# A change to a kernel

A Trainium2 kernel in raw Bass. Each change is traced through the code before it is run; then its result is given, and at the end why.

## The inputs

From the reference program:

~~~python
kernel_name = 'mk_cond_resid_d1_seqx_r2_324d77'
_drawn_inputs = setup_inputs
def setup_inputs(seed: int=0):
    np.random.seed(seed)
    _w = jnp.asarray
    def _rec_inputs():
        import jax
        import jax.numpy as jnp
        _rk = jax.random.key(seed)
        x = 7.22e-05 + 1 * jax.random.normal(jax.random.fold_in(_rk, 1), (16, 512, 1024), jnp.float32)
        _lenS = 512 - jax.random.randint(jax.random.fold_in(_rk, 7), (16,), 0, max(1, 512 // 4) + 1, jnp.int32)
        _lenS2 = 512 - jax.random.randint(jax.random.fold_in(_rk, 8), (16,), 0, max(1, 512 // 4) + 1, jnp.int32)
        cond_2048 = jax.random.bernoulli(jax.random.fold_in(_rk, 11), 0.5063, (16, 1024)).astype(jnp.float32)
        return (x, cond_2048)
    x, cond_2048 = _rec_inputs()
    def _L0_cond_setup():
        import jax, jax.numpy as jnp
        import numpy as np
        NH = 8
        NEG = -1e+30
        key = jax.random.key(seed)
        k1, k2, k3, k4 = jax.random.split(key, 4)
        B, D, T = (4, 512, 1024)
        x = jax.random.normal(k1, (B, D, T), dtype=jnp.float32)
        mask = jax.random.randint(k2, (B, T), 0, 2).astype(jnp.float32)
        lim = float(np.sqrt(6.0 / (D + D)))
        Wq = jax.random.uniform(k3, (D, D), dtype=jnp.float32, minval=-lim, maxval=lim)
        Wo = jax.random.uniform(k4, (D, D), dtype=jnp.float32, minval=-lim, maxval=lim)
        return {'x': x, 'mask': mask, 'Wq': Wq, 'Wo': Wo}
    _L0_cond_all = _L0_cond_setup()
    _L0_cond_in = {k: v for k, v in _L0_cond_all.items() if k in ('Wq', 'Wo')}
    del _L0_cond_all
    return {'x': x, 'cond_2048': cond_2048, 'L0_cond_Wq': _L0_cond_in['Wq'], 'L0_cond_Wo': _L0_cond_in['Wo']}
def setup_inputs(seed=0):
    import zlib
    import numpy as np
    out = dict(_drawn_inputs(seed))
    spreads = {}
    factors = {}
    for name, (base, spread) in spreads.items():
        noise = np.random.default_rng([zlib.crc32(name.encode()), seed]).standard_normal(out[name].shape)
        drawn = base * np.exp(spread * noise) if base else spread * noise
        out[name] = jnp.asarray(drawn.astype(out[name].dtype))
    for name, factor in factors.items():
        out[name] = (out[name] * factor).astype(out[name].dtype)
    return out
~~~

## The kernel

This version passes the check below. Parts that the changes do not touch are left out, as marked.

~~~python
from contextlib import ExitStack
import concourse.bass as bass
from concourse import mybir
P = 128
F32 = mybir.dt.float32
F32R = mybir.dt.float32r
BF16 = mybir.dt.bfloat16
F16 = mybir.dt.float16
I32 = mybir.dt.int32
ALU = mybir.AluOpType
ACT = mybir.ActivationFunctionType
AX = mybir.AxisListType
HEADS = 8
DK = 64
PAIRS = HEADS // 2
NEG = -1e30
SLOTS = 4
OPA, OPB, OPY, OPX = range(4)
class Form:
    def __init__(self, name, NT, R, T, NP, NA, NC, keeps_q):
        self.name, self.NT, self.R, self.T = name, NT, R, T
        self.C = NT * R
        self.H = self.C // 2
        self.NTALL = -(-T // R)
        self.RL = T - R * (self.NTALL - 1)
        self.NTAIL = self.NTALL - NT
        self.NP, self.NA, self.NC = NP, NA, NC
        self.keeps_q = keeps_q
    def rows(self, k):
        return self.RL if k == self.NTALL - 1 else self.R
def misc_jobs(form, has_prev, has_next):
    NT = form.NT
    table = {(h, k): [] for h in range(HEADS) for k in range(NT)}
    outs, xts = out_steps(form), \
        [(3, 2), (3, 3), (3, 4), (3, 4), (4, 0)] if NT == 5 else \
        [(3, 4), (3, 4), (3, 5), (3, 5), (3, 6), (3, 6), (3, 7), (3, 7)]
    for h in range(HEADS):
        if h % 2 == 1 and (h < 7 or has_next):
            table[h, 0].append(("V", ((h + 1) // 2, 0)))
            table[h, 2].append(("V", ((h + 1) // 2, 1)))
        if h < 4 or has_next:
            table[h, 1 if h % 2 else 3].append(("proj", (h // 2 + 2, h % 2)))
        if h > 0 or has_prev:
            table[h, 2].append(("L", h - 1))
    if has_prev:
        for k, at in enumerate(outs):
            table[at].append(("out", k))
    if has_next:
        for k, at in enumerate(xts):
            table[at].append(("xT", k))
        table[5, 0].append(("xbar", 0))
        table[5, 4].append(("w", 0))
    for h in range(HEADS - 1 + has_next):
        table[h, 0].append(("mT", h + 1))
    for jobs in table.values():
        assert all(name not in TWO_PARTS for name, _ in jobs[:-2])
    return table
TWO_PARTS = ("proj", "out", "w")
LATE = ("proj", "out", "w", "mT")
def out_steps(form):
    return [(1, 0), (1, 3), (1, 4), (2, 0), (2, 1)] if form.NT == 5 else \
        [(0, 5), (0, 5), (0, 6), (0, 6), (0, 7), (0, 7), (1, 1), (1, 3)]
def pool_jobs(form, has_prev, has_next):
    NT, NTAIL = form.NT, form.NTAIL
    table = {(h, k): [] for h in range(HEADS) for k in range(NT)}
    steps = list(table)
    scatters = [steps[steps.index(at) + 2] for at in out_steps(form)]
    gathers = [max(steps[steps.index(at) + 2], (1, 4)) for at in scatters]
    if has_prev:
        for i, at in enumerate(scatters):
            table[at].append(("scatter", i))
    if has_next:
        for i in range(NTAIL):
            table[0, 1 + i].append(("gather", NT + i))
            table[6, 1 + i].append(("add_w", i))
            table[7, 1 + i].append(("scatter_tail", i))
        for i in range(NT):
            table[gathers[i]].append(("gather", i))
    return table
def vector_jobs(form, has_prev, has_next):
    table = {(h, k, a): [] for h in range(HEADS) for k in range(form.NT) for a in range(2)}
    for h in range(HEADS):
        if h > 0 or has_prev:
            for quarter, at in enumerate([(2, 1), (3, 0), (3, 1), (4, 0)]):
                table[(h, *at)].append(("reciprocal", quarter))
            table[h, 4, 1].append(("scale", 0))
        if h > 1 or has_prev:
            table[h, 0, 0].append(("scale", 1))
    if has_next:
        table[2, 4, 0].append(("masks", 0))
        table[3, 1, 1].append(("zero_masked", 0))
        steps = [at for at in table if at >= (3, 4, 0)]
        for i in range(1, form.NTALL):
            table[steps[i - 1]].append(("sum_tokens", i))
    return table
def front_jobs(form):
    return ([("xT", k, -1) for k in range(form.NT)] + [("xbar", 0, -1), ("w", 0, -1)]
            + [("proj", (g, half), 0) for g in range(2) for half in range(2)]
            + [("V", (0, 0), 0), ("V", (0, 1), 0), ("mT", 0, 0)])
def tail_jobs(form):
    return [("L", -1, 0)] + [("out", k, 0) for k in range(form.NT)]
def with_banks(form):
    def give(jobs, start, two_back):
        out = []
        for i, (name, arg, back) in enumerate(jobs):
            out.append((name, arg, (start + i) % 2, two_back[-2]))
            two_back = [two_back[-1], (name, arg, back)]
        return out, two_back
    def give_table(table, start, two_back):
        steps = list(table)
        flat, two_back = give([(*job, 0) for at in steps for job in table[at]], start, two_back)
        flat = iter(flat)
        return {at: [next(flat) for _ in table[at]] for at in steps}, two_back
    def one_later(two_back):
        return [(name, arg, back - 1) for name, arg, back in two_back]
    def count(table):
        return sum(map(len, table.values()))
    tables = [misc_jobs(form, False, True), misc_jobs(form, True, True), misc_jobs(form, True, False)]
    assert count(tables[1]) % 2 == 0
    front, end = give(front_jobs(form), 0, [None, None])
    at = len(front)
    first, end = give_table(tables[0], at, end)
    at += count(tables[0])
    mid, same_end = give_table(tables[1], at, one_later(end))
    assert same_end == end
    last, end = give_table(tables[2], at, one_later(end))
    tail, _ = give(tail_jobs(form), at + count(tables[2]), one_later(end))
    return front, first, mid, last, tail
def at_least(eng, sem, value):
    if not isinstance(value, int) or value > 0:
        eng.wait_ge(sem, value)
def wait_alone(eng, sem, value, passed):
    if not isinstance(value, int) or value > 0:
        eng.wait_ge(sem, value)
        eng.sem_inc(passed, 1)
def attention_kernel(nc, x_rows, mask_t, wq, wqT, woT, out_rows, B, T, D):
    KD = D // P
    TT = T // P
    forms = [Form("small", 5, 116, T, 4, 2, 2, True), Form("full", 8, 128, T, 2, 1, 1, False)]
    SCALE = float(DK) ** -0.5
    with ExitStack() as ctx:
        def sb(name, shape, dt, stack=ctx):
            return stack.enter_context(nc.sbuf_tensor(name, shape, dt))
        def psum(name, shape, dt):
            return ctx.enter_context(nc.psum_tensor(name, shape, dt))
        def sem(name):
            return ctx.enter_context(nc.semaphore(name))
        ST = [psum(f"scores{i}", [P, 512], F32) for i in range(3)]
        MX = [psum(f"max_scores{i}", [P, 512], F32) for i in range(2)]
        CT = psum("ctx_psum", [P, 512], F32)
        MB = [psum(f"misc{i}", [P, 512], F32) for i in range(2)]
        wqT_sb = sb("wqT_sb", [P, KD, D], F32)
        woT_sb = sb("woT_sb", [P, KD, D], F32)
        G = sb("G", [P, KD, D], F32)
        ident = sb("ident", [P, P], F32)
        identR = sb("identR", [P, P], F32R)
        ones64 = sb("ones64", [P, DK], F32)
        meanT = sb("meanT", [P, P], F32)
        n_all = sb("n_all", [P, B], F32)
        n_max = sb("n_max", [P, 1], F32)
        n_max_i = sb("n_max_i", [P, 1], I32)
        pos = sb("pos", [P, TT, B], F32)
        tokid = sb("tokid", [P, TT, B], F32)
        sems = {n: sem(n) for n in (
            "loaded mask_loaded consts_made iotas_made consts_cast mask_cast counted pos_step pos_done g_made g_kept "
            "place_step onehots_made perm_made idx_made jidx_made ops_cleared").split()}
        loaded, mask_loaded, consts_made, iotas_made, consts_cast, mask_cast, counted, pos_step, pos_done, g_made, \
            g_kept, place_step, onehots_made, perm_made, idx_made, jidx_made, ops_cleared = sems.values()
        s_ready, mx_ready, pv_done = sem("s_ready"), sem("mx_ready"), sem("pv_done")
        xT_ready, xbar_ready, w_ready = sem("xT_ready"), sem("xbar_ready"), sem("w_ready")
        proj_ready, v_ready, mT_ready = sem("proj_ready"), sem("v_ready"), sem("mT_ready")
        l_ready, out_ready = sem("l_ready"), sem("out_ready")
        exp_done, xT_kept, hi_done, v_kept = sem("exp_done"), sem("xT_kept"), sem("hi_done"), sem("v_kept")
        xbar_kept, w_kept, ct_kept, q_kept = sem("xbar_kept"), sem("w_kept"), sem("ct_kept"), sem("q_kept")
        mx_red, mcol_done, mrow_done, lo_done = sem("mx_red"), sem("mcol_done"), sem("mrow_done"), sem("lo_done")
        ctx_done, xv_done, xsum_step, mask_step = sem("ctx_done"), sem("xv_done"), sem("xsum_step"), sem("mask_step")
        out_step, out_done, rsum_done = sem("out_step"), sem("out_done"), sem("rsum_done")
        recip_step = sem("recip_step")
        pacc_step, idx_copied, tail_added = sem("pacc_step"), sem("idx_copied"), sem("tail_added")
        sp_passed, pool_passed = sem("sp_passed"), sem("pool_passed")
        dup = [sem(f"dup{i}") for i in range(SLOTS)]
        mrow_put = [sem(f"mrow_put{i}") for i in range(2)]
        gathered = [sem(f"gathered{i}") for i in range(TT)]
        scattered = [sem(f"scattered{i}") for i in range(TT)]
        gathered_tail, scattered_tail = sem("gathered_tail"), sem("scattered_tail")
        tensors = [{} for _ in forms]
        for f, t in zip(forms, tensors):
            def keep(name, shape, dt, stack=ctx, t=t, f=f):
                t[name] = sb(f"{f.name}_{name}", shape, dt, stack)
            keep("idx", [P, B, f.NTALL], I32)
            keep("jidx", [P, f.NTALL], F32)
            keep("idx_cur", [P, 2, f.NTALL], I32)
            keep("valid", [P, 2, f.NT], F32)
            keep("inv", [P, 2, f.NT], F32)
            keep("kbias", [P, 2, f.NT], F32)
        start = ExitStack()
        wq_sb = sb("wq_sb", [P, KD, D], F32, start)
        mask_f = sb("mask_f", [P, TT, B], F32, start)
        mask_b = sb("mask_b", [P, TT, B], BF16, start)
        tri = sb("tri", [P, P], BF16, start)
        ones_b = sb("ones_b", [P, P], BF16, start)
        cnt = sb("cnt", [P, TT, B], F32, start)
        behind = sb("behind", [P, TT, B], F32, start)
        tokid_i = sb("tokid_i", [P, TT, B], I32, start)
        start.close()
        for f, t in zip(forms, tensors):
            own = ExitStack()
            def keep(name, shape, dt, stack=own, t=t, f=f):
                t[name] = sb(f"{f.name}_{name}", shape, dt, stack)
            keep("xg", [P, 2, f.NTALL, D], F32)
            keep("xcT", [P, KD, f.C], F32)
            tables = ExitStack()
            t["jh"] = sb(f"{f.name}_jh", [P, TT, B], F32, tables)
            t["jl"] = sb(f"{f.name}_jl", [P, TT, B], F32, tables)
            t["tileno"] = sb(f"{f.name}_tileno", [P, f.NTALL], F32, tables)
            t["tileno_i"] = sb(f"{f.name}_tileno_i", [P, f.NTALL], I32, tables)
            t["rowno"] = sb(f"{f.name}_rowno", [P, f.R], F32, tables)
            t["rowno_i"] = sb(f"{f.name}_rowno_i", [P, f.R], I32, tables)
            t["jidx_i"] = sb(f"{f.name}_jidx_i", [P, f.NTALL], I32, tables)
# ... lines 220 to 245 left out
        plans = [with_banks(f) for f in forms]
        def run_batches(eng, form, plan, batch, tail):
            front, first, mid, last, tail_plan = plan
            batch(0, 0, first, False, True)
            batch(1, 1, mid, True, True)
            with eng.Fori(2, B - 2, 2) as b:
                batch(b, 0, mid, True, True)
                batch(b + 1, 1, mid, True, True)
            batch(B - 2, 0, mid, True, True)
            batch(B - 1, 1, last, True, False)
            tail(tail_plan)
        def either_form(eng, body):
            eng.wait_ge(pos_done, 2)
            n = eng.value_load(n_max_i[0:1, 0:1], min_val=0, max_val=T)
            with eng.If(n <= forms[0].C):
                body(forms[0], tensors[0], plans[0])
            with eng.Else():
                body(forms[1], tensors[1], plans[1])
        @block.sync
        def _(sp):
# ... lines 266 to 268 left out
            def body(f, t, plan):
                NT, R = f.NT, f.R
                def copy_operands(s, h):
                    slot, r0, stage = h % SLOTS, DK * (h % 2), (h // 2) % 2
                    hi = t["H"][r0:r0 + DK, stage, :]
                    lo = t["L"][r0:r0 + DK, stage, :]
                    wait_alone(sp, lo_done, s - h % 2 + 2, sp_passed)
                    wait_alone(sp, s_ready, 2 * NT * (s - SLOTS + 1), sp_passed)
                    for op, half, src in ((OPA, 0, hi), (OPA, 1, lo), (OPB, 0, hi), (OPB, 1, hi), (OPY, 0, hi),
                                          (OPX, 0, lo)):
                        sp.dma_start(t["ops"][DK * half:DK * half + DK, slot, op, :].bitcast(F32),
                                     src.bitcast(F32)).then_inc(dup[slot], 16)
                def put_max_row(s, h):
                    wait_alone(sp, mrow_done, s + 1, sp_passed)
                    sp.dma_start(t["ops"][DK:DK + 1, h % SLOTS, OPX, :].bitcast(F32).rearrange("o (k r) -> o k r", r=R),
                                 t["mrow"][:, h % 2, :].bitcast(F32)).then_inc(mrow_put[h % 2], 16)
# ... lines 285 to 288 left out
                put_max_row(0, 0)
                def batch(b, par, table, has_prev, has_next):
                    for h in range(HEADS):
                        s = HEADS * b + h
                        if h < HEADS - 1 or has_next:
                            put_max_row(s + 1, h + 1)
                        if h < HEADS - 3 or has_next:
                            copy_operands(s + 3, h + 3)
                run_batches(sp, f, plan, batch, lambda tail: None)
            either_form(sp, body)
        @block.gpsimd
        def _(pool):
# ... lines 301 to 311 left out
            def body(f, t, plan):
                NT, R, NTALL, NTAIL = f.NT, f.R, f.NTALL, f.NTAIL
# ... lines 314 to 318 left out
                def gather(b, par, k):
                    copies = NT + (1 if NTAIL else 0)
                    if k == NT:
                        at_least(pool, scattered_tail, 16 * NTAIL * (b - 1))
# ... lines 323 to 330 left out
                    nc.gpsimd.indirect_dma_start(
                        out=t["xg"][:r, par, k, :], out_offset=None, in_=x_rows,
                        in_offset=bass.IndirectOffsetOnAxis(ap=t["idx_cur"][:r, par, k:k + 1], axis=0),
                    ).then_inc(gathered[k] if k < NT else gathered_tail, 16)
                def scatter(par, k, done):
                    r = f.rows(k)
                    nc.gpsimd.indirect_dma_start(
                        out=out_rows, in_=t["xg"][:r, par, k, :], in_offset=None,
                        out_offset=bass.IndirectOffsetOnAxis(ap=t["idx_cur"][:r, par, k:k + 1], axis=0),
                    ).then_inc(done, 16)
                def add_w(b, par, i):
                    if i == 0:
                        at_least(pool, w_kept, b + 1)
                        at_least(pool, xsum_step, (NTALL - 1) * (b + 1))
                    r, xk = f.rows(NT + i), t["xg"][:, par, NT + i, :]
                    nc.gpsimd.tensor_tensor(xk[:r], xk[:r], t["w"][:r, par, :], ALU.add).then_inc(tail_added, 1)
                def scatter_tail(b, par, i):
                    if i == 0:
                        wait_alone(pool, tail_added, NTAIL * (b + 1), pool_passed)
                    scatter(par, NT + i, scattered_tail)
                def job(name, arg, b, par):
                    if name == "scatter":
                        wait_alone(pool, out_done, NT * (b - 1) + arg + 1, pool_passed)
                        scatter(1 - par, arg, scattered[arg])
                    elif name == "gather":
                        gather(b + 1, 1 - par, arg)
                    elif name == "add_w":
                        add_w(b + 1, 1 - par, arg)
                    elif name == "scatter_tail":
                        scatter_tail(b + 1, 1 - par, arg)
                def add_tile(s, h, k):
                    acc, p0 = t["Pacc"][:R, h % f.NA], (NT * h + k) % f.NP
                    if k == 1:
                        at_least(pool, l_ready, s - f.NA + 1)
                        other = t["Pt"][:R, (NT * h) % f.NP]
                    else:
                        pool.wait_ge(pacc_step, (NT - 1) * s + k - 1)
                        other = acc
                    pool.wait_ge(exp_done, 2 * (NT * s + k) + 2)
                    nc.gpsimd.tensor_tensor(acc, other, t["Pt"][:R, p0], ALU.add).then_inc(pacc_step, 1)
                for k in [*range(NT, NTALL), *range(NT)]:
                    gather(0, 0, k)
                for i in range(NTAIL):
                    add_w(0, 0, i)
                for i in range(NTAIL):
                    scatter_tail(0, 0, i)
                def batch(b, par, table, has_prev, has_next):
                    jobs = pool_jobs(f, has_prev, has_next)
                    for h in range(HEADS):
                        for k in range(NT):
                            if k > 0:
                                add_tile(HEADS * b + h, h, k)
                            for name, arg in jobs[h, k]:
                                job(name, arg, b, par)
                def tail(jobs):
                    for i in range(NT):
                        pool.wait_ge(out_done, NT * (B - 1) + i + 1)
                        scatter((B - 1) % 2, i, scattered[i])
                    for i in range(NT):
                        pool.wait_ge(scattered[i], 16 * B)
                    at_least(pool, scattered_tail, 16 * NTAIL * B)
# ... lines 392 to 394 left out
        def _(act):
# ... lines 396 to 398 left out
            def body(f, t, plan):
                NT, R, C, H = f.NT, f.R, f.C, f.H
                def job(name, arg, bank, b, par):
                    if name == "xT":
                        act.wait_ge(xT_ready, NT * (b + 1) + arg + 1)
                        at_least(act, proj_ready, 2 * PAIRS * (b + 1))
                        nc.scalar.copy(t["xcT"][:, :, R * arg:R * arg + R],
                                       MB[bank][:, 0:KD * R].rearrange("p (c r) -> p c r", c=KD)).then_inc(xT_kept, 1)
                    elif name == "xbar":
                        act.wait_ge(xbar_ready, b + 2)
                        at_least(act, w_ready, b + 1)
                        nc.scalar.copy(t["xbarT"][:].rearrange("p k n -> p (k n)"), MB[bank][:, 0:KD * P]).then_inc(xbar_kept, 1)
                    elif name == "w":
                        act.wait_ge(w_ready, b + 2)
                        at_least(act, out_done, NT * b)
                        at_least(act, tail_added, f.NTAIL * b)
                        nc.scalar.copy(t["w"][:, 1 - par, :], MB[bank][:, 0:D]).then_inc(w_kept, 1)
                    elif name == "proj":
                        g, half = arg
                        p = PAIRS * b + g
                        act.wait_ge(proj_ready, 2 * p + half + 1)
                        at_least(act, lo_done, 2 * p - 2)
                        at_least(act, dup[(2 * g) % SLOTS], 96 * (2 * b + g // 2))
                        at_least(act, dup[(2 * g + 1) % SLOTS], 96 * (2 * b + g // 2))
                        at_least(act, v_ready, 2 * p - 2)
                        cols = slice(half * H, half * H + H)
                        q = MB[bank][:, 0:H]
                        if f.keeps_q:
                            nc.scalar.copy(t["Q"][:, g % 2, cols], q).then_inc(q_kept, 1)
                            act.wait_ge(q_kept, 2 * p + half + 1)
                            q = t["Q"][:, g % 2, cols]
                        nc.scalar.copy(t["H"][:, g % 2, cols], q).then_inc(hi_done, 1)
                    elif name == "V":
                        g, part = arg
                        p = PAIRS * b + g
                        n = min(4, NT - 4 * part)
                        act.wait_ge(v_ready, 2 * p + part + 1)
                        at_least(act, pv_done, NT * (2 * p - 2))
                        nc.scalar.copy(t["V"][:R, g % 2, 4 * part:4 * part + n, :],
                                       MB[bank][:R, 0:n * P].rearrange("r (k c) -> r k c", k=n)).then_inc(v_kept, 1)
                def keep_ctx(s, h):
                    act.wait_ge(pv_done, NT * (s + 1))
                    at_least(act, ctx_done, s)
                    nc.scalar.copy(t["ctxraw"][:], CT[:, 0:H]).then_inc(ct_kept, 1)
                for name, arg, bank, before in plan[0]:
                    job(name, arg, bank, 0 if name in ("proj", "V") else -1, 1)
                def batch(b, par, table, has_prev, has_next):
                    for h in range(HEADS):
                        s = HEADS * b + h
                        for k in range(NT):
                            if k == 1 and (h > 0 or has_prev):
                                keep_ctx(s - 1, h - 1)
                            n = NT * s + k
                            if h == 0 and k == 0:
                                act.wait_ge(mask_step, 3 * (b + 1))
                            at_least(act, pv_done, n - f.NP + 1)
# ... lines 455 to 458 left out
                            for half in range(2):
                                act.wait_ge(s_ready, 2 * n + half + 1)
                                nc.scalar.activation(t["Pt"][:R, (NT * h + k) % f.NP, half, :],
                                                     ST[(2 * (NT * h + k) + half) % 3][:R, 0:H], ACT.Exp,
                                                     bias=t["kbias"][:R, par, k:k + 1],
                                                     scale=SCALE).then_inc(exp_done, 1)
                            for name, arg, bank, before in table[h, k]:
                                job(name, arg, bank, b, par)
                def tail(jobs):
                    keep_ctx(HEADS * B - 1, HEADS - 1)
# ... lines 469 to 471 left out
        def _(dve):
# ... lines 473 to 495 left out
            def body(f, t, plan):
                NT, R, C, H, NTALL = f.NT, f.R, f.C, f.H, f.NTALL
# ... lines 498 to 533 left out
                nc.vector.memset(t["ops"][DK:DK + 1, :, OPY, :].bitcast(F32), 1.0).then_inc(ops_cleared, 1)
                def masks(b, par):
                    n = n_all[:, bass.ds(b, 1)]
                    j = t["jidx"][:, 0:NT]
                    at_least(dve, exp_done, 2 * NT * HEADS * (b - 1))
                    at_least(dve, out_done, NT * (b - 1))
                    nc.vector.tensor_scalar(t["valid"][:, par, :], j, n, None, ALU.is_lt).then_inc(mask_step, 1)
                    nc.vector.tensor_scalar(t["inv"][:, par, :], j, n, None, ALU.is_ge).then_inc(mask_step, 1)
                    nc.vector.tensor_scalar(t["kbias"][:, par, :], j, n, NEG, ALU.is_ge, ALU.mult).then_inc(mask_step, 1)
                    dve.wait_ge(mask_step, 3 * (b + 1))
                def zero_masked(b, par, k):
                    dve.wait_ge(gathered[k], 16 * (b + 1))
                    at_least(dve, xT_ready, NT * b + k + 1 - f.NA)
                    nc.vector.tensor_scalar(t["xv"][:R, k % f.NA, :], t["xg"][:R, par, k, :], t["valid"][:R, par, k:k + 1],
                                            None, ALU.mult).then_inc(xv_done, 1)
                def sum_tokens(b, par, k):
                    acc, r = t["xsum"], f.rows(k)
                    if k == 1:
                        for i in range(NT):
                            dve.wait_ge(gathered[i], 16 * (b + 1))
                        at_least(dve, gathered_tail, 16 * f.NTAIL * (b + 1))
                        at_least(dve, xbar_ready, b)
                        other = t["xg"][:R, par, 0, :]
                    else:
                        dve.wait_ge(xsum_step, (NTALL - 1) * b + k - 1)
                        other = acc[:r]
                    nc.vector.tensor_tensor(acc[:r], other, t["xg"][:r, par, k, :], ALU.add).then_inc(xsum_step, 1)
                def reduce_max(s, h, m):
                    dve.wait_ge(mx_ready, 2 * NT * s + m + 1)
                    nc.vector.tensor_reduce(t["mxp"][:R, h % 2, m // 2, m % 2:m % 2 + 1], MX[m % 2][:R, 0:H], AX.X,
                                            ALU.max).then_inc(mx_red, 1)
                    if m == 2 * NT - 1:
                        dve.wait_ge(mx_red, 2 * NT * (s + 1))
                        at_least(dve, mT_ready, s - 1)
                        nc.vector.tensor_reduce(t["mcol"][:R, h % 2, :], t["mxp"][:R, h % 2], AX.X, ALU.max,
                                                negate=True).then_inc(mcol_done, 1)
                def job(name, arg, bank, b, par, s):
                    if name == "mT":
                        h = arg
                        dve.wait_ge(mT_ready, s + 1)
                        at_least(dve, mrow_put[h % 2], 16 * ((HEADS // 2) * b + h // 2))
                        nc.vector.tensor_copy(t["mrow"][:, h % 2, :], MB[bank][:NT, 0:R]).then_inc(mrow_done, 1)
                    elif name == "proj":
                        g, half = arg
                        p = PAIRS * b + g
                        dve.wait_ge(hi_done, 2 * p + half + 1)
                        cols = slice(half * H, half * H + H)
                        q = t["Q"][:, g % 2, cols] if f.keeps_q else MB[bank][:, 0:H]
                        nc.vector.tensor_tensor(t["L"][:, g % 2, cols], q,
                                                t["H"][:, g % 2, cols].bitcast(F32), ALU.subtract).then_inc(lo_done, 1)
                    elif name == "L":
                        dve.wait_ge(l_ready, s + 1)
                        at_least(dve, ctx_done, s)
                        nc.vector.tensor_scalar(t["rsum"][:], MB[bank][:, 0:H], 1e-30, None,
                                                ALU.max).then_inc(rsum_done, 1)
                    elif name == "out":
                        finish_tile(b - 1, 1 - par, arg, bank)
                    elif name == "xT":
                        if arg + 1 < NT:
                            zero_masked(b + 1, 1 - par, arg + 1)
                def reciprocal(s, quarter):
                    dve.wait_ge(rsum_done, s + 1)
                    cols = slice(H * quarter // 4, H * (quarter + 1) // 4)
                    nc.vector.reciprocal(t["rsum"][:, cols], t["rsum"][:, cols]).then_inc(recip_step, 1)
                def scale(s, h, b, par, half):
                    if half == 0:
                        dve.wait_ge(recip_step, 4 * (s + 1))
                        dve.wait_ge(ct_kept, s + 1)
                        if h == 0:
                            at_least(dve, out_ready, NT * (b - f.NC + 1))
                    r0, pr = DK * half, DK * (h % 2)
                    last = nc.vector.tensor_tensor(
                        t["ctxT"][pr:pr + DK, par % f.NC, h // 2, half * H:half * H + H],
                        t["rsum"][r0:r0 + DK, :], t["ctxraw"][r0:r0 + DK, :], ALU.mult)
                    if half == 1:
                        last.then_inc(ctx_done, 1)
                def alone(name, arg, b, par, h):
                    if name == "reciprocal":
                        reciprocal(HEADS * b + h, arg)
                    elif name == "scale":
                        if h < 0:
                            scale(HEADS * b + h, HEADS + h, b - 1, 1 - par, arg)
                        else:
                            scale(HEADS * b + h, h, b, par, arg)
                    elif name == "masks":
                        masks(b + 1, 1 - par)
                    elif name == "zero_masked":
                        zero_masked(b + 1, 1 - par, arg)
                    elif name == "sum_tokens":
                        sum_tokens(b + 1, 1 - par, arg)
                def finish_tile(b, par, k, bank):
                    xk = t["xg"][:R, par, k, :]
                    dve.wait_ge(out_ready, NT * b + k + 1)
                    dve.wait_ge(w_kept, b + 1)
                    at_least(dve, out_done, NT * b + k)
                    nc.vector.scalar_tensor_tensor(out=t["xsum"][:R], in0=MB[bank][:R, 0:D],
                                                   scalar=t["valid"][:R, par, k:k + 1], in1=xk, op0=ALU.mult,
                                                   op1=ALU.add).then_inc(out_step, 1)
                    dve.wait_ge(out_step, NT * b + k + 1)
                    nc.vector.scalar_tensor_tensor(out=xk, in0=t["w"][:R, par, :], scalar=t["inv"][:R, par, k:k + 1],
                                                   in1=t["xsum"][:R], op0=ALU.mult, op1=ALU.add).then_inc(out_done, 1)
                masks(0, 0)
                zero_masked(0, 0, 0)
                for name, arg, bank, before in plan[0]:
                    if name == "xT":
                        job(name, arg, bank, -1, 1, 0)
                        if arg == NT - 1:
                            for k in range(1, NTALL):
                                sum_tokens(0, 0, k)
                    elif name == "mT":
                        for s in range(2):
                            for m in range(2 * NT):
                                reduce_max(s, s, m)
                            if s == 0:
                                job(name, arg, bank, 0, 0, 0)
                    else:
                        job(name, arg, bank, 0, 0, 0)
                def batch(b, par, table, has_prev, has_next):
                    extras = vector_jobs(f, has_prev, has_next)
                    late = []
                    for h in range(HEADS):
                        s = HEADS * b + h
                        for k in range(NT):
                            for a in range(2):
                                if h < HEADS - 2 or has_next:
                                    reduce_max(s + 2, h + 2, 2 * k + a)
                                due = [j for j in table[h, k] if j[0] not in LATE] if a == 1 else late
                                for name, arg, bank, before in due:
                                    job(name, arg, bank, b, par, s + 1 if name == "mT" else s - 1)
                                if a == 1:
                                    late = [j for j in table[h, k] if j[0] in LATE]
                                for name, arg in extras[h, k, a]:
                                    alone(name, arg, b, par, h - 1 if k > 0 else h - 2)
                    assert not late
                def tail(jobs):
                    alone("scale", 1, B, B % 2, -2)
                    for name, arg, bank, before in jobs:
                        job(name, arg, bank, B, B % 2, HEADS * B - 1)
                        if name == "L":
                            for quarter in range(4):
                                alone("reciprocal", quarter, B, B % 2, -1)
                            for half in range(2):
                                alone("scale", half, B, B % 2, -1)
                run_batches(dve, f, plan, batch, tail)
            either_form(dve, body)
        @block.tensor
        def _(pe):
            pe.wait_ge(consts_made, 7)
            pe.wait_ge(mask_cast, 1)
            for tt in range(TT):
                for u in range(tt + 1):
                    nc.tensor.matmul(ST[0][:, B * tt:B * tt + B], tri[:] if u == tt else ones_b[:], mask_b[:, u, :],
                                     start=(u == 0), stop=(u == tt))
            for u in range(TT):
                last = nc.tensor.matmul(ST[1][:, 0:B], ones_b[:], mask_b[:, u, :], start=(u == 0), stop=(u == TT - 1))
            last.then_inc(counted, 1)
            pe.wait_ge(loaded, 48)
            for k in range(KD):
                at_least(pe, g_kept, k - 1)
                for m in range(KD):
                    last = nc.tensor.matmul(MB[k % 2][:, 0:D], wq_sb[:, m, P * k:P * k + P], woT_sb[:, m, :],
                                            start=(m == 0), stop=(m == KD - 1))
                last.then_inc(g_made, 1)
            def body(f, t, plan):
                NT, R, C, H, NTALL = f.NT, f.R, f.C, f.H, f.NTALL
                pe.wait_ge(onehots_made, TT + 1)
                with pe.Fori(0, B) as b:
                    for tt in range(TT):
                        last = nc.tensor.matmul(ST[2][:R, bass.ds(b * NTALL, NTALL)], t["hot_row"][:, tt, b, :],
                                                t["hot_tile"][:, tt, b, :], start=(tt == 0), stop=(tt == TT - 1))
                    last.then_inc(perm_made, 1)
                pe.wait_ge(g_kept, KD)
                def tile_cols(i):
                    return slice(R * i, R * i + R)
                def half_cols(i):
                    return slice(H * i, H * i + H)
                def max_scores(s, s4, h, m):
                    ops = t["ops"][:, h % SLOTS]
                    if m == 0:
                        pe.wait_ge(dup[h % SLOTS], 96 * (s4 + 1))
                    at_least(pe, mx_red, 2 * NT * s + m - 1)
                    nc.tensor.matmul(MX[m % 2][:R, 0:H], ops[:, OPA, tile_cols(m // 2)], ops[:, OPB, half_cols(m % 2)],
                                     start=True, stop=True).then_inc(mx_ready, 1)
                def scores(s, s2, h, k):
                    ops = t["ops"][:, h % SLOTS]
                    if k == 0:
                        pe.wait_ge(mrow_put[h % 2], 16 * (s2 + 1))
                    banks, count = [], 2 * NT * HEADS
                    for half in range(2):
                        u = 2 * (NT * h + k) + half
                        banks.append(ST[u % 3])
                        last_user = u - 3 if u >= 3 else next(v for v in range(-1, -4, -1) if (count + v - u) % 3 == 0)
                        at_least(pe, exp_done, 2 * NT * (s - h) + last_user + 1)
                        nc.tensor.matmul(banks[half][:R, 0:H], ops[:, OPA, tile_cols(k)], ops[:, OPB, half_cols(half)],
                                         start=True, stop=False)
                    for half in range(2):
                        nc.tensor.matmul(banks[half][:R, 0:H], ops[:, OPY, tile_cols(k)], ops[:, OPX, half_cols(half)],
                                         start=False, stop=True).then_inc(s_ready, 1)
                def times_values(s, p, h, k):
                    if k == 0:
                        at_least(pe, ct_kept, s)
                        at_least(pe, v_kept, 2 * p + 2)
                    for half in range(2):
                        pe.wait_ge(exp_done, 2 * (NT * s + k) + half + 1)
                        last = nc.tensor.matmul(CT[DK * half:DK * half + DK, 0:H],
                                                t["V"][:R, (h // 2) % 2, k, DK * (h % 2):DK * (h % 2) + DK],
                                                t["Pt"][:R, (NT * h + k) % f.NP, half, :],
                                                start=(k == 0), stop=(k == NT - 1))
                    last.then_inc(pv_done, 1)
                def bank_left(name, arg, b):
                    if name == "xT":
                        at_least(pe, xT_kept, NT * (b + 1) + arg + 1)
                    elif name == "xbar":
                        at_least(pe, xbar_kept, b + 2)
                    elif name == "w":
                        at_least(pe, w_kept, b + 2)
                    elif name == "proj":
                        at_least(pe, q_kept if f.keeps_q else lo_done, 2 * (PAIRS * b + arg[0]) + arg[1] + 1)
                    elif name == "V":
                        at_least(pe, v_kept, 2 * (PAIRS * b + arg[0]) + arg[1] + 1)
                    elif name == "mT":
                        at_least(pe, mrow_done, HEADS * b + arg + 1)
                    elif name == "L":
                        at_least(pe, rsum_done, HEADS * b + arg + 1)
                    elif name == "out":
                        at_least(pe, out_step, NT * (b - 1) + arg + 1)
                def job(name, arg, bank, before, b, par, s, chunks=range(KD)):
                    mb = MB[bank]
                    if before and chunks[0] == 0:
                        bank_left(before[0], before[1], b + before[2])
                    if name == "xT":
                        pe.wait_ge(xv_done, NT * (b + 1) + arg + 1)
                        for c in range(KD):
                            last = nc.tensor.transpose(mb[:, R * c:R * c + R], t["xv"][:R, arg % f.NA, P * c:P * c + P],
                                                       ident[:R, :R])
                        last.then_inc(xT_ready, 1)
                    elif name == "xbar":
                        pe.wait_ge(xsum_step, (NTALL - 1) * (b + 2))
                        for c in range(KD):
                            last = nc.tensor.matmul(mb[:, P * c:P * c + P], t["xsum"][:R, P * c:P * c + P], meanT[:R, :],
                                                    start=True, stop=True)
                        last.then_inc(xbar_ready, 1)
                    elif name == "w":
                        if chunks[0] == 0:
                            pe.wait_ge(xbar_kept, b + 2)
                        for c in chunks:
                            last = nc.tensor.matmul(mb[:, 0:D], t["xbarT"][:, c, :], G[:, c, :],
                                                    start=(c == 0), stop=(c == KD - 1))
                        if c == KD - 1:
                            last.then_inc(w_ready, 1)
                    elif name == "proj":
                        g, half = arg
                        if chunks[0] == 0:
                            pe.wait_ge(xT_kept, NT * (b + g // PAIRS + 1))
                        for c in chunks:
                            last = nc.tensor.matmul(mb[:, 0:H], wqT_sb[:, c, P * (g % PAIRS):P * (g % PAIRS) + P],
# ... lines 790 to 792 left out
                    elif name == "V":
                        g, part = arg
                        pe.wait_ge(q_kept if f.keeps_q else lo_done, 2 * (PAIRS * b + g) + 2)
                        for i in range(min(4, NT - 4 * part)):
                            cols = tile_cols(4 * part + i)
# ... lines 798 to 804 left out
                        last.then_inc(v_ready, 1)
                    elif name == "mT":
                        pe.wait_ge(mcol_done, s + 1)
                        nc.tensor.transpose(mb[:NT, 0:R], t["mcol"][:R, arg % 2, :], ident[:R, :R]).then_inc(mT_ready, 1)
# ... lines 809 to 822 left out
                for (name, arg, bank, before), (_, _, b) in zip(plan[0], front_jobs(f)):
                    if before:
                        bank_left(*before)
                    if name == "mT":
                        for m in range(2 * NT):
                            max_scores(0, 0, 0, m)
# ... lines 829 to 831 left out
                def misc(jobs, b, par, s, part):
                    for name, arg, bank, before in jobs:
                        sj = s + 1 if name == "mT" else s - 1
                        if name in TWO_PARTS:
                            job(name, arg, bank, before, b, par, sj, range(KD // 2 * part, KD // 2 * (part + 1)))
                        elif part == (name in ("xT", "mT")):
                            job(name, arg, bank, before, b, par, sj)
                def batch(b, par, table, has_prev, has_next):
                    for h in range(HEADS):
                        s = HEADS * b + h
                        for k in range(NT):
                            ahead = h < HEADS - 2 or has_next
                            if ahead:
                                max_scores(s + 2, 2 * b + (h + 2) // SLOTS, h + 2, 2 * k)
# ... lines 846 to 851 left out
                            elif h > 0:
                                times_values(s - 1, PAIRS * b + (h - 1) // 2, h - 1, NT - 1)
                            elif has_prev:
                                times_values(s - 1, PAIRS * b - 1, HEADS - 1, NT - 1)
                            misc(table[h, k], b, par, s, 1)
                def tail(jobs):
                    times_values(HEADS * B - 1, PAIRS * B - 1, HEADS - 1, NT - 1)
                    for name, arg, bank, before in jobs:
                        job(name, arg, bank, before, B, B % 2, HEADS * B - 1)
                run_batches(pe, f, plan, batch, tail)
            either_form(pe, body)
def kernel(x, cond_2048, L0_cond_Wq, L0_cond_Wo):
# ... lines 864 to 867 left out
    B, D, T = x.shape
# ... lines 869 to 878 left out
    ins = [nc.dram_tensor(n, a.shape, F32, kind="ExternalInput").ap() for n, a in arrays.items()]
    out = nc.dram_tensor("out_rows", (B * T, D), F32, kind="ExternalOutput").ap()
    attention_kernel(nc, *ins, out, B, T, D)
    got = run_bass_kernel_spmd(nc, [arrays], core_ids=[0]).results[0]["out_rows"]
    return np.ascontiguousarray(got.reshape(B, T, D).transpose(0, 2, 1))
~~~

## The check

Each version is built for the chip and then run in the instruction-level simulator with its race detector on. The run must end, and the outputs must be finite and agree with the reference within bounds. A version can fail by a data race, a semaphore race, a deadlock, NaN or inf, wrong values, a read of memory that it has not written, or a refusal by the build. The simulator fills memory that was never written with NaN and refuses most reads of bytes that still belong to an earlier tile.

## Change 1, to the kernel above

~~~diff
--- before.py
+++ after.py
@@ -25,31 +25,31 @@
         self.RL = T - R * (self.NTALL - 1)
         self.NTAIL = self.NTALL - NT
         self.NP, self.NA, self.NC = NP, NA, NC
+        self.late_scale = NT < 6
         self.keeps_q = keeps_q
     def rows(self, k):
         return self.RL if k == self.NTALL - 1 else self.R
 def misc_jobs(form, has_prev, has_next):
     NT = form.NT
     table = {(h, k): [] for h in range(HEADS) for k in range(NT)}
-    outs, xts = out_steps(form), \
-        [(3, 2), (3, 3), (3, 4), (3, 4), (4, 0)] if NT == 5 else \
-        [(3, 4), (3, 4), (3, 5), (3, 5), (3, 6), (3, 6), (3, 7), (3, 7)]
     for h in range(HEADS):
         if h % 2 == 1 and (h < 7 or has_next):
             table[h, 0].append(("V", ((h + 1) // 2, 0)))
-            table[h, 2].append(("V", ((h + 1) // 2, 1)))
-        if h < 4 or has_next:
-            table[h, 1 if h % 2 else 3].append(("proj", (h // 2 + 2, h % 2)))
+            table[h, 1].append(("V", ((h + 1) // 2, 1)))
         if h > 0 or has_prev:
             table[h, 2].append(("L", h - 1))
+    for at, pair in (((0, 3), (2, 1)), ((1, 3), (3, 0)), ((2, 3), (3, 1)), ((4, 1), (4, 0)), ((4, 3), (4, 1)),
+                     ((5, 3), (5, 0)), ((6, 3), (5, 1)), ((7, 3), (6, 0))):
+        if at < (4, 0) or has_next:
+            table[at].append(("proj", pair))
     if has_prev:
-        for k, at in enumerate(outs):
+        for k, at in enumerate(out_steps(form)):
             table[at].append(("out", k))
     if has_next:
-        for k, at in enumerate(xts):
-            table[at].append(("xT", k))
-        table[5, 0].append(("xbar", 0))
-        table[5, 4].append(("w", 0))
+        for k in range(NT):
+            table[3, k].append(("xT", k))
+        table[6, 0].append(("xbar", 0))
+        table[6, 1].append(("w", 0))
     for h in range(HEADS - 1 + has_next):
         table[h, 0].append(("mT", h + 1))
     for jobs in table.values():
@@ -58,7 +58,7 @@
 TWO_PARTS = ("proj", "out", "w")
 LATE = ("proj", "out", "w", "mT")
 def out_steps(form):
-    return [(1, 0), (1, 3), (1, 4), (2, 0), (2, 1)] if form.NT == 5 else \
+    return [(1, 1), (1, 2), (1, 4), (2, 0), (2, 1)] if form.NT == 5 else \
         [(0, 5), (0, 5), (0, 6), (0, 6), (0, 7), (0, 7), (1, 1), (1, 3)]
 def pool_jobs(form, has_prev, has_next):
     NT, NTAIL = form.NT, form.NTAIL
@@ -72,8 +72,8 @@
     if has_next:
         for i in range(NTAIL):
             table[0, 1 + i].append(("gather", NT + i))
-            table[6, 1 + i].append(("add_w", i))
-            table[7, 1 + i].append(("scatter_tail", i))
+            table[[(6, 3), (6, 4), (7, 1), (7, 2)][i]].append(("add_w", i))
+            table[7, 3 + i // 2].append(("scatter_tail", i))
         for i in range(NT):
             table[gathers[i]].append(("gather", i))
     return table
@@ -84,19 +84,21 @@
             for quarter, at in enumerate([(2, 1), (3, 0), (3, 1), (4, 0)]):
                 table[(h, *at)].append(("reciprocal", quarter))
             table[h, 4, 1].append(("scale", 0))
-        if h > 1 or has_prev:
+            if not form.late_scale:
+                table[h, 4, 1].append(("scale", 1))
+        if form.late_scale and (h > 1 or has_prev):
             table[h, 0, 0].append(("scale", 1))
     if has_next:
-        table[2, 4, 0].append(("masks", 0))
-        table[3, 1, 1].append(("zero_masked", 0))
-        steps = [at for at in table if at >= (3, 4, 0)]
+        table[2, 2, 0].append(("masks", 0))
+        table[2, 4, 1].append(("zero_masked", 0))
+        steps = [(h, *at) for h in (4, 5) for at in ((0, 1), (1, 0), (1, 1), (2, 0))]
         for i in range(1, form.NTALL):
             table[steps[i - 1]].append(("sum_tokens", i))
     return table
 def front_jobs(form):
     return ([("xT", k, -1) for k in range(form.NT)] + [("xbar", 0, -1), ("w", 0, -1)]
             + [("proj", (g, half), 0) for g in range(2) for half in range(2)]
-            + [("V", (0, 0), 0), ("V", (0, 1), 0), ("mT", 0, 0)])
+            + [("V", (0, 0), 0), ("V", (0, 1), 0), ("proj", (2, 0), 0), ("mT", 0, 0)])
 def tail_jobs(form):
     return [("L", -1, 0)] + [("out", k, 0) for k in range(form.NT)]
 def with_banks(form):
@@ -666,7 +668,8 @@
                                     alone(name, arg, b, par, h - 1 if k > 0 else h - 2)
                     assert not late
                 def tail(jobs):
-                    alone("scale", 1, B, B % 2, -2)
+                    if f.late_scale:
+                        alone("scale", 1, B, B % 2, -2)
                     for name, arg, bank, before in jobs:
                         job(name, arg, bank, B, B % 2, HEADS * B - 1)
                         if name == "L":
~~~

### Trace

1. Hunks in order.
- `Form.late_scale = NT < 6`: true for small (NT 5), false for full (NT 8).
- `misc_jobs`: V part 1 moves to (h,1); proj goes to a fixed list ending in (6,0); xT to (3,k); xbar to (6,0); w to (6,1). This touches MB banks, H, L, Q, xcT, `proj_ready`, `lo_done`, `dup`.
- `out_steps` small: (1,1),(1,2),(1,4),(2,0),(2,1). The scatter and gather steps follow from it.
- `pool_jobs`: add_w at (6,3),(6,4),(7,1),(7,2); scatter_tail at (7,3),(7,4).
- `vector_jobs`: in full, scale 1 joins scale 0; masks at (2,2,0); zero_masked 0 at (2,4,1); sum_tokens in heads 4 and 5.
- `front_jobs`: proj (2,0) before mT. DVE tail: the scale is guarded by `late_scale`.

2. Which form runs? Bernoulli 0.5063 over 1024 gives counts near 518 with deviation 16, and small holds C = 580. So small runs: NTALL 9, NTAIL 4, RL 96.

3. Are the proj counts whole? The front makes (0,0)..(2,0), five. Batch 0 adds (2,1),(3,0),(3,1), reaching 8, then (4,0)..(6,0), reaching 13; the next batch's (2,1) is the 14th. (6,0) gives p = 4b+6, which is pair 2 of batch b+1. The last batch keeps only entries below (4,0). The sequence is gapless.

4. Bank planning. The mid table holds V 8, proj 8, L 8, mT 8, xbar, w, out 5, xT 5 = 44, which is even. The first and mid tables both end with L 6 at (7,2) and proj (6,0) at (7,3), so `same_end == end` holds. The front has 15 jobs: proj (2,0) is index 13, bank 1, two back V(0,0) at index 11, also bank 1. The first job of batch 0, mT 1, is index 15 and waits for proj (2,0): `q_kept` 5. In a later batch its back is -1, giving PAIRS*(b-1)+6, the same pair. The TWO_PARTS assertion sees at most three jobs in a step, such as [V, xT 0, mT 4] at (3,0), whose only leading name is V.

5. Does the new front proj overwrite live H, L or Q of stage 0? ACT with g=2, p=2 waits `lo_done` 2, `dup[0]` and `dup[1]` 96, and `v_ready` 2. Those are L of pair 0, the copies of heads 0 and 1, and both V parts of pair 0, which precede it in the front. DVE writes L only after `hi_done` 5, behind those waits. Can it hang? The SP copies of heads 0 and 1 need `lo_done` 2, met by the first two proj jobs. The SP lines before `put_max_row(0, 0)` are left out, but those copies need nothing later than that.

6. Could a later copy satisfy that `dup` wait? Head 4 goes into slot 0 and needs `lo_done` 6, that is proj (2,1), which ACT reaches after the wait. The increments are therefore ordered.

7. The other proj jobs on ACT. (3,0) at (1,3) needs `v_ready` 4: V(1) at (1,0),(1,1); and `dup[3]` 96: the copy of head 3, issued in head 0. (4,0) at (4,1) needs V(2) from (3,1) and copies of heads 4 and 5, which need `lo_done` 6 and scores through head 1. (5,0) at (5,3) needs V(3,1) at (5,1) and the copy of head 7, gated by scores of head 3. (6,0) at (7,3) needs V(4,1) at (7,1) and heads 8 and 9, gated by scores of head 5. Every source is earlier.

8. Are operands still ready in time? Head 6 needs `lo_done` 8: (3,1) at (2,3), DVE at (2,4); its max scores start in head 4. Head 8 uses (4,1) at (4,3), max scores in head 6. Head 10 uses (5,1) at (6,3), max scores in the next head 0. V(2), V(3), V(4) follow (2,1), (3,1), (4,1).

9. xT at (3,k) overwrites xcT. ACT waits `proj_ready` 8(b+1), met by (3,1) at (2,3). proj (4,0) waits `xT_kept` NT*(b+2), complete after (3,4). At (3,0), PE runs V, then xT 0 and mT 4 in part 1; mT 4 reuses V's bank and waits for `v_kept`. ACT does V before xT, so there is no cycle. V(2,1) waits for xT 0's copy and xT 1 for `mrow_done`, which DVE gives at (3,1,0). Is max score m=2 issued before that PE wait? The printed order puts `max_scores(..., 2 * k)` first in the step; some lines between are left out.

10. zero_masked. Tile 0 at (2,4,1) waits for `gathered[0]`, issued by Pool at (2,0); tile 4 at (3,3,1), issued at (3,0). The two xv slots are held by `xT_ready` NT*b+k-1. masks at (2,2,0): out 4 at (2,1) is LATE, so `finish_tile` runs in the due list of (2,2,0), before the extras. Then `out_done >= NT*(b-1)` is already attainable, and valid and inv of the old batch are no longer needed.

11. out. Out 0 at (1,1) needs head 7's second scale at (1,0,0) on DVE, earlier. Out 1 at (1,2) reuses out 0's bank and waits `out_step` from (1,2,0), which needs `out_ready` from (1,1). Out 3 waits for proj (3,0)'s `q_kept`; mT 3 for out 2; L 1 for `mrow_done` at (2,1,0). Scatters at (1,3),(1,4),(2,1),(2,2),(2,3) wait for `out_done` from strictly earlier DVE steps.

12. The xsum chain. Eight steps serve i = 1..8, ending at (5,2,0). The first write waits for every gather, which follows scatter and `out_done`, so `finish_tile` has left xsum. xbar at (6,0) waits `xsum_step` 8(b+2). w at (6,1) waits `xbar_kept` b+2, which ACT gives in (6,0) without needing a later PE step. proj (5,1) at (6,3) waits for `w_kept`.

13. Tails. add_w at (6,3) waits `w_kept` b+2 and the full `xsum_step`; scatter_tail at (7,3) waits for all four adds. Tail gathers still come at (0,1..4) of the next batch, after the same scatters in Pool order. L 6 needs Pool's head 6 sums, and Pool waits there for nothing later.

14. Full form and tail. Scale 1 at (h,4,1) uses h-1, as does scale 0, and the tail drops the duplicate. Head 7 is thus finished before out at (0,5).

15. No fault emerged. The riskiest new access is front proj (2,0) writing stage 0 of H while heads 0 and 1 are copied; `at_least(act, dup[(2 * g + 1) % SLOTS], 96 * (2 * b + g // 2))` and its twin close it. Residual risk is the unseen order inside a PE step. The forecast is a pass.

Verdict before the run: it passes the check (chance of passing: 86 in 100).

### Result

The version passed the check.

## Why change 1 passed

A near version deadlocked:

~~~text
DeadlockException: Deadlock detected!
simulate(): machine quiescent with 34 timeline(s) still parked — deadlock:
  core 0 I-14558: parked on SemWait { wait: SyncWait { sync_type: semaphore, id: 118, ant_name: Some("mx_ready"), wait_mode: sem_ge_imm, wait_value: Some(106), wait_reg: None }, receive_overhead_ns: 7 }
  core 0 I-1716: parked on SemWait { wait: SyncWait { sync_type: semaphore, id: 150, ant_name: Some("tail_added"), wait_mode: sem_ge_imm, wait_value: Some(8), wait_reg: None }, receive_overhead_ns: 8 }
[cut]
~~~

From that version to this one:

~~~diff
--- before.py
+++ after.py
@@ -74,5 +74,5 @@
             table[0, 1 + i].append(("gather", NT + i))
             table[[(6, 3), (6, 4), (7, 1), (7, 2)][i]].append(("add_w", i))
-            table[[(7, 2), (7, 3), (7, 4), (7, 4)][i]].append(("scatter_tail", i))
+            table[7, 3 + i // 2].append(("scatter_tail", i))
         for i in range(NT):
             table[gathers[i]].append(("gather", i))
@@ -90,5 +90,5 @@
             table[h, 0, 0].append(("scale", 1))
     if has_next:
-        table[2, 1, 0].append(("masks", 0))
+        table[2, 2, 0].append(("masks", 0))
         table[2, 4, 1].append(("zero_masked", 0))
         steps = [(h, *at) for h in (4, 5) for at in ((0, 1), (1, 0), (1, 1), (2, 0))]
~~~

The tightest place is Pool's own program order in head 7. `scatter_tail` 0 runs `wait_alone(pool, tail_added, NTAIL * (b + 1), pool_passed)`, which asks for all four adds, and Pool itself issues those adds. Here the last add is at (7,2), while `table[7, 3 + i // 2].append(("scatter_tail", i))` puts the first scatter at (7,3).

The near version put `scatter_tail` 0 at (7,2). The loop over `i` appends it at i = 0 and `add_w` 3 only at i = 3, so the list at (7,2) is `scatter_tail` 0, then `add_w` 3. The front gives `tail_added` 4 and batch 0 three more, so Pool waits for 8 at 7, with the missing add behind the wait. That is the wait for `tail_added` 8 on which the message shows I-1716 parked. The `mx_ready` 106 wait is `reduce_max` of s = 10, m = 5, run by DVE in batch 1 at (0,2). It likely starves because PE is held at L of head 7, whose sums Pool never finishes; L's own lines are not printed.

The second hunk removes another hang, not reached in that run. In batch 1, `masks` at (2,1,0) would wait for `out_done` 5, but tile 4 is finished by DVE at (2,2,0). At (2,2,0) the `late` list runs before the extras, so the count is met. The rule comes from the code: an in-order engine cannot wait for its own later increment.

On a chip. No chip run of this version is shown, and a pass in the simulator leaves that open.

The trace in hindsight. The forecast was right. Steps 10 and 13 decided it. Step 10 set `masks` behind `finish_tile` of tile 4 in the same step, and step 13 set `scatter_tail` at (7,3) behind all four adds; these are the two orders that the near version broke. Step 4 slips in one detail: in a later batch the job two before `mT` 1 is L 6, and it is the second job, L of head 7 at (0,2), that waits for proj (6,0) with back -1; the bank order holds all the same. The other steps stand. Step 13 did not look at the append order inside one step's list, which decided the near version; here the adds and scatters share no step, so nothing hung on it. Step 15 named the front proj (2,0) write to H, closed by the `dup` waits, as riskiest, away from the place where the near version hung. The PE order in step 9, the SP lines in step 5 and the L operands in step 13 rested partly on left-out lines; the pass settles those doubts for the simulator, in the small form that step 2 selects.

To carry over. When jobs move in a static schedule, list each engine's jobs in append order within a step and check that a wait for a full count comes after every increment that the same engine issues. Do the same for jobs deferred to the next step, such as those in `LATE`.
